# A change to a kernel

A Trainium2 kernel in raw Bass. Each change is traced through the code before it is run; then its result is given, and at the end why.

## The inputs

The reference program's inputs, by name, type and shape:

~~~text
x: float32 [16, 128, 256]
ctx_2048: float32 [16, 128, 256]
mask_BxS2_bk0: bool [16, 128]
L0_ffn_router_w: float32 [256, 16]
L0_ffn_router_b: float32 [16]
L0_ffn_expert_w: float32 [256, 256]
L0_ffn_expert_b: float32 [256]
L1_ffn_w_r: float32 [256]
L1_ffn_b_r: float32 []
L1_ffn_w1: float32 [256, 1024]
L1_ffn_b1: float32 [1024]
L1_ffn_w2: float32 [1024, 256]
L1_ffn_b2: float32 [256]
~~~

## The kernel

This version passes the check below. Parts that the changes do not touch are left out, as marked.

~~~python
from contextlib import ExitStack
import concourse.bass as bass
from concourse import mybir
F32 = mybir.dt.float32
BF16 = mybir.dt.bfloat16
I32 = mybir.dt.int32
U8 = mybir.dt.uint8
ALU = mybir.AluOpType
ACT = mybir.ActivationFunctionType
AX = mybir.AxisListType
P = 128
NB = 16
D = 256
NH = 8
C = P // NH
Q = 32
NU = NB // 2
STEPS = 2 * NH
NE = 16
KE = NB * P // NE
KT = P // 2
DF = 4 * D
NF = DF // P
NG = 4
EPS = 1e-5
MASKED = -1e30
SLOTS = 3
QROWS = 6 * C
SROWS = QROWS + 2
BITS_A_TURN = 5
SEARCH_BITS = 30
def build_program(nc, x, ctx_2048, mask, router_w, router_b, expert_w, expert_b,
                  w_r, b_r, w1, b1, w2, b2, out):
    with ExitStack() as stack:
        def sb(name, shape, dt=F32):
            return stack.enter_context(nc.sbuf_tensor(name, shape, dt))
        def bank(name):
            return stack.enter_context(nc.psum_tensor(name, [P, 512], F32))
        def sem(name):
            return stack.enter_context(nc.semaphore(name))
        q_parts_dram = nc.dram_tensor("q_parts_dram", (NU, 3, C, NH, 2 * D), BF16, kind="Internal").ap()
        k_parts_dram = nc.dram_tensor("k_parts_dram", (NU, 3, C, NH, 2 * D), BF16, kind="Internal").ap()
        xs = sb("xs", [P, NB, D])
        ctx = sb("ctx", [P, NB, D])
        ctx_stage = sb("ctx_stage", [P, 2, D])
        x_stage = sb("x_stage", [P, 2, D])
        x_new = sb("x_new", [P, 2, D])
        x_new3 = sb("x_new3", [P, 2, D])
        vt = sb("vt", [P, NB, 2, P])
        values_ones = sb("values_ones", [P, 2, 2, NH // 2, 2, Q])
        y = sb("y", [P, NB, D])
        q_stack = sb("q_stack", [P, SLOTS, NH, 2, D], BF16)
        k_stack = sb("k_stack", [P, SLOTS, NH, 2, D], BF16)
        probs = sb("probs", [P, 4, 512])
        mv0 = sb("mv0", [P, 2, 2])
        st = sb("st", [P, 2, 6])
        var16 = sb("var16", [P, 2])
        rstd_q = sb("rstd_q", [P, 2])
        minus_half = sb("minus_half", [P, 2])
        qn = sb("qn", [P, 2, D])
        q_rest = sb("q_rest", [P, 2 * D])
        q_parts = sb("q_parts", [P, 3, 2 * D], BF16)
        k_rest = sb("k_rest", [P, 2 * D])
        k_parts = sb("k_parts", [P, 3, 2 * D], BF16)
        row_max = sb("row_max", [P, 2, 2, NH])
        neg_max = sb("neg_max", [NH, 2, 2, D], BF16)
        low = sb("low", [P, 1])
        high = sb("high", [P, 1])
        num_low = sb("num_low", [P, 2, D])
        sum_high = sb("sum_high", [P, 2, D])
        numer = sb("numer", [P, 2, D])
        denom = sb("denom", [P, 2, D])
        denom_inv = sb("denom_inv", [P, 2, D])
        denom_own = sb("denom_own", [P, 2, D])
        mv = sb("mv", [P, 2, 2])
        var_eps = sb("var_eps", [P, 2])
        rstd = sb("rstd", [P, 2])
        xn = sb("xn", [P, 2, D])
        xnt = sb("xnt", [P, 2, 2, P])
        wr_moving = sb("wr_moving", [P, 2, D + NE])
        eb_rows = sb("eb_rows", [P, D + NE])
        logits = sb("logits", [P, NB, NE])
        lg_max = sb("lg_max", [P, NB])
        lg_sum = sb("lg_sum", [P, NB])
        lg_inv = sb("lg_inv", [P, NB])
        st_probs = sb("st_probs", [P, 2, P])
        ident = sb("ident", [P, P])
        ident_bf = sb("ident_bf", [P, P], BF16)
        earlier = sb("earlier", [P, P])
        same_expert = sb("same_expert", [P, P], BF16)
        earlier_batch = sb("earlier_batch", [P, P], BF16)
        batch_of = sb("batch_of", [P, NH])
        free_i = sb("free_i", [P, P], I32)
        part_i = sb("part_i", [P, 1], I32)
        work_i = sb("work_i", [P, P], I32)
        work_p = sb("work_p", [P, 2], I32)
        half_i = sb("half_i", [P, 1], I32)
        free_f = sb("free_f", [P, P])
        part_f = sb("part_f", [P, 1])
        free_lo = sb("free_lo", [P, P])
        free_hi = sb("free_hi", [P, P])
        part_lo = sb("part_lo", [P, 1])
        part_hi = sb("part_hi", [P, 1])
        ones = sb("ones", [P, P])
        ones_bf = sb("ones_bf", [2, 2 * D], BF16)
        junk = sb("junk", [P, 2, P])
        bits = sb("bits", [P, 2], I32)
        thr = sb("thr", [P, 1], I32)
        cand = sb("cand", [P, 1], I32)
        taken = sb("taken", [P, 1], I32)
        count = sb("count", [P, 1], BF16)
        above = sb("above", [P, 2, P])
        equal = sb("equal", [P, 2, P])
        running = sb("running", [P, 2, P])
        totals = sb("totals", [P, 2], BF16)
        base = sb("base", [P, 2])
        need = sb("need", [P, 1])
        gated = sb("gated", [P, 2, P])
        gate = sb("gate", [P, NB])
        mask_u8 = sb("mask_u8", [P, NB, P], U8)
        mask_bias = sb("mask_bias", [1, NB, P], BF16)
        valid = sb("valid", [P, NB])
        sc_max = sb("sc_max", [P, 2])
        sc_bias = sb("sc_bias", [P, 2])
        sc_sum = sb("sc_sum", [P, 2])
        sc_inv = sb("sc_inv", [P, 2])
        sc_coef = sb("sc_coef", [P, 2])
        attn = sb("attn", [P, 2, P])
        attn_t = sb("attn_t", [P, 2, P])
        st3 = sb("st3", [P, 2, 6])
        mv3 = sb("mv3", [P, 2, 2])
        var_eps3 = sb("var_eps3", [P, 2])
        rstd3 = sb("rstd3", [P, 2])
        z = sb("z", [P, 2, D])
        z_work = sb("z_work", [P, 2, D])
        wr_rows = sb("wr_rows", [P, D])
        br_rows = sb("br_rows", [P, 1])
        score0 = sb("score0", [P, 2])
        score = sb("score", [P, 2])
        rank_gt = sb("rank_gt", [P, 2])
        rank_eq = sb("rank_eq", [P, 2])
        rank = sb("rank", [P, 2])
        cmp_work = sb("cmp_work", [P, 2, P])
        pick = sb("pick", [P, 2, KT])
        pick_bf = sb("pick_bf", [P, NB, KT], BF16)
        zg = q_stack[:, 0].rearrange("p h b n -> p (h b n)").bitcast(F32).rearrange("p (k t) -> p k t", k=2)
        w1s = k_stack[:, 0].rearrange("p h b n -> p (h b n)").bitcast(F32).rearrange("p (k f) -> p k f", k=2)
        w2s = k_stack[:, 1].rearrange("p h b n -> p (h b n)").bitcast(F32).rearrange("p (k n) -> p k n", k=NF)
        b1s = sb("b1s", [P, NF])
        b2_rows = sb("b2_rows", [P, D])
# ... lines 151 to 157 left out
        t0_bank = bank("t0_bank")
        t1_bank = bank("t1_bank")
        c_bank, d_bank = score_bank, scoret_bank
        hid_bank, y_bank, put_bank = pv_bank, t0_bank, [t1_bank, t0_bank]
        pick_t_psum = t1_bank[:, 0:P // 2].bitcast(BF16)
        names = """passed kept w_ones x_loaded ctx_loaded staged parts_written stacks_loaded w_small w_big mask_loaded consts_dma
        iota_done ident_done consts_done ones_done k_high k_rest k_mid k_split q_ready q_high q_rest q_mid q_split stats_q var_q root_q
        var1 root1 values_ready even_taken div_step bn1
        scores_ready max_done scorest_ready exp_done pv_done max_t ctx_t vt_done neg_hi neg_done
        x1_done stats1 xn_ready xn_t xnt_copied yw_ready yw_done
        bn_q sh_exp st_t st_copied cand_ready counted totalled gt_counted gt_total eq_counted eq_total gated_ready gate_t gate_done
        c_bn c_stats c_var c_root c_xn c_xn_t c_xnt c_scores c_max c_bias c_exp c_attn_t c_attnt c_coef c_read c_x3
        d_bn d_stats d_var d_root d_z d_dot d_score d_rank d_row d_pick d_pickbf d_gath d_zg
# ... lines 171 to 174 left out
        def is_first(u):
            return isinstance(u, int) and u == 0
        def is_n(u, n):
            return isinstance(u, int) and u == n
        def wait_apart(eng, semaphore, value):
            eng.wait_ge(semaphore, value)
            eng.sem_inc(s["passed"], 1)
        @block.sync
        def _(sp):
            x_rows = x.rearrange("b c n -> c b n")
            ctx_rows = ctx_2048.rearrange("b c n -> c b n")
            def load_stage(u):
                if not is_first(u):
                    sp.wait_ge(s["ctx_t"], u)
                    sp.wait_ge(s["k_split"], u)
                    sp.wait_ge(s["q_split"], u)
                sp.dma_start(ctx_stage[:, :, :], ctx_rows[:, bass.ds(2 * u, 2), :]).then_inc(s["staged"], 16)
                sp.dma_start(x_stage[:, :, :], x_rows[:, bass.ds(2 * u, 2), :]).then_inc(s["staged"], 16)
            def write_k_parts(u):
                sp.wait_ge(s["k_split"], u + 1)
                for part in range(3):
                    sp.dma_start(k_parts_dram[u, part].rearrange("d h n -> h d n"),
                                 k_parts[:, part, :]).then_inc(s["parts_written"], 16)
            def write_q_parts(u):
                sp.wait_ge(s["q_split"], u + 1)
                for part in range(3):
                    sp.dma_start(q_parts_dram[u, part].rearrange("d h n -> h d n"),
                                 q_parts[:, part, :]).then_inc(s["parts_written"], 16)
            def load_stacks(u, reused):
# ... lines 204 to 216 left out
                sp.dma_start(k_to[5 * C:6 * C], k_rows[0:C]).then_inc(s["stacks_loaded"], 16)
                sp.dma_start(q_to[0:3 * C], q_rows[0:1].to_broadcast([3, C, n])).then_inc(s["stacks_loaded"], 16)
                sp.dma_start(q_to[3 * C:5 * C], q_rows[1:2].to_broadcast([2, C, n])).then_inc(s["stacks_loaded"], 16)
                sp.dma_start(q_to[5 * C:6 * C], q_rows[2]).then_inc(s["stacks_loaded"], 16)
            def load_neg_max(u, i):
                wait_apart(sp, s["neg_done"], 2 * u + i + 1)
                for part in range(2):
                    sp.dma_start(q_stack[QROWS + part:QROWS + part + 1, u % SLOTS, :, i, :],
                                 neg_max[:, i, part, :]).then_inc(neg_loaded[i], 16)
            def load_small():
                for half in range(2):
                    sp.dma_start(wr_moving[:, half, 0:D], expert_w[half * P:(half + 1) * P, :]).then_inc(s["w_small"], 16)
                    sp.dma_start(wr_moving[:, half, D:D + NE], router_w[half * P:(half + 1) * P, :]).then_inc(s["w_small"], 16)
                for dst, row in ((eb_rows[:, 0:D], expert_b), (eb_rows[:, D:D + NE], router_b),
                                 (wr_rows[:, :], w_r), (b2_rows[:, :], b2)):
                    sp.dma_start(dst, row.rearrange("(a n) -> a n", a=1).to_broadcast([P, row.shape[0]])).then_inc(s["w_small"], 16)
                sp.dma_start(br_rows[:, :], b_r.to_broadcast([P, 1])).then_inc(s["w_small"], 16)
                with nc.allow_non_contiguous_dma(reason="1024 single biases, one per partition and block"):
                    sp.dma_start(b1s[:, :], b1.rearrange("(k p) -> p k", p=P)).then_inc(s["w_big"], 16)
            load_stage(0)
            sp.dma_start(mask_u8[:, :, :], mask.rearrange("(a b) m -> a b m", a=1).to_broadcast([P, NB, P])).then_inc(s["mask_loaded"], 16)
            sp.wait_ge(s["ones_done"], 1)
            sp.dma_start(k_stack[QROWS:SROWS].rearrange("p s h b n -> p (s h) (b n)"),
                         ones_bf[:, :].unsqueeze(1).to_broadcast([2, SLOTS * NH, 2 * D])).then_inc(s["w_ones"], 16)
            write_k_parts(0)
            write_q_parts(0)
# ... lines 243 to 251 left out
            def unit(u, more_stage, more_parts, more_max, reused):
                load_neg_max(u, 1)
                if more_parts:
                    write_k_parts(u + 2)
                    write_q_parts(u + 2)
                    if more_stage:
                        load_stage(u + 3)
                    load_stacks(u + 2, reused)
                if more_max:
                    load_neg_max(u + 1, 0)
            unit(0, True, True, True, False)
            unit(1, True, True, True, True)
            with sp.Fori(2, NU - 3) as u:
                unit(u, True, True, True, True)
            unit(NU - 3, False, True, True, True)
# ... lines 267 to 271 left out
            def store(t):
                sp.wait_ge(s["f_out"], 2 * t + 2)
                sp.dma_start(out.rearrange("b t n -> t b n")[:, bass.ds(2 * t, 2), :],
                             out_rows[:, bass.ds(2 * t, 2), :]).then_inc(s["out_stored"], 16)
            with sp.Fori(0, NU) as t:
                store(t)
            sp.wait_ge(s["out_stored"], 16 * NU)
        @block.gpsimd
        def _(pool):
            pool.iota(free_i[:, :], pattern=[[1, P]], base=0, channel_multiplier=0).then_inc(s["iota_done"], 1)
            pool.wait_ge(s["iota_done"], 1)
            pool.iota(part_i[:, :], pattern=[[0, 1]], base=0, channel_multiplier=1).then_inc(s["iota_done"], 1)
            pool.wait_ge(s["ones_done"], 1)
            def rest_k(u):
                wait_apart(pool, s["k_high"], u + 1)
                pool.tensor_tensor(k_rest[:, :], ctx_stage[:, :, :].rearrange("p b n -> p (b n)"), k_parts[:, 0, :],
                                   ALU.subtract).then_inc(s["k_rest"], 1)
            def low_k(u):
                wait_apart(pool, s["k_mid"], u + 1)
                pool.tensor_tensor(k_parts[:, 2, :], k_rest[:, :], k_parts[:, 1, :], ALU.subtract).then_inc(s["k_split"], 1)
            def rest_q(u):
                wait_apart(pool, s["q_high"], u + 1)
                pool.tensor_tensor(q_rest[:, :], qn[:, :, :].rearrange("p b n -> p (b n)"), q_parts[:, 0, :],
                                   ALU.subtract).then_inc(s["q_rest"], 1)
            def low_q(u):
                wait_apart(pool, s["q_mid"], u + 1)
                pool.tensor_tensor(q_parts[:, 2, :], q_rest[:, :], q_parts[:, 1, :], ALU.subtract).then_inc(s["q_split"], 1)
            def inverse_root(dst, variance, work, factor, known, summed, ready, n):
                wait_apart(pool, s[known], n + 1)
                pool.tensor_scalar(work, variance, EPS, factor, ALU.add, ALU.mult).then_inc(s[summed], 1)
                wait_apart(pool, s[summed], n + 1)
                pool.tensor_tensor(dst, work, minus_half[:, 0:dst.shape[1]], ALU.pow).then_inc(s[ready], 1)
            def root_q(u):
                inverse_root(rstd_q[:, :], mv0[:, :, 1], var16[:, :], float(C), "stats_q", "var_q", "root_q", u)
            def root_rows(b, i):
                inverse_root(rstd[:, i:i + 1], mv[:, i, 1:2], var_eps[:, i:i + 1], 1.0, "stats1", "var1", "root1", b)
            def keep_rows(rows, b, i):
                pool.tensor_copy(xs[:, b, :], rows[:, i, :]).then_inc(s["kept"], 1)
            def fill_values(b, u, i, first):
                if not first:
                    pool.wait_ge(s["pv_done"], NH * (b - 1))
                wait_apart(pool, s["vt_done"], u + 1)
                for odd in range(2):
                    from_ = vt[:, b, :, :].rearrange("p k (q o c) -> p k q o c", q=NH // 2, o=2)[:, :, :, odd, :]
                    ins = pool.tensor_copy(values_ones[:, i, :, :, odd, odd * C:odd * C + C], from_)
                ins.then_inc(s["values_ready"], 1)
# ... lines 318 to 347 left out
            def c_roots(t):
                for i in range(2):
                    inverse_root(rstd[:, i:i + 1], mv[:, i, 1:2], var_eps[:, i:i + 1], 1.0,
                                 "c_stats", "c_var", "c_root", 2 * t + i)
# ... lines 352 to 372 left out
        def _(dve):
# ... lines 374 to 378 left out
            k = [0]
            def link(ins):
                k[0] += 1
                ins.then_inc(s["consts_done"], 1)
                dve.wait_ge(s["consts_done"], k[0])
            dve.tensor_copy(free_f[:, :], free_i[:, :])
            link(dve.tensor_copy(part_f[:, :], part_i[:, :]))
            dve.tensor_scalar(ident[:, :], free_f[:, :], part_f[:, 0:1], None, ALU.is_equal).then_inc(s["ident_done"], 1)
            dve.wait_ge(s["ident_done"], 1)
            def stats_q(u):
                if not is_first(u):
                    dve.wait_ge(s["q_split"], u)
                dve.wait_ge(s["staged"], 32 * (u + 1))
                for i in range(2):
                    dve.bn_stats(st[:, i, :], x_stage[:, i, :]).then_inc(s["bn_q"], 1)
                wait_apart(dve, s["bn_q"], 2 * u + 2)
                dve.bn_aggr(mv0[:, 0, :], st[:, 0, :])
                dve.bn_aggr(mv0[:, 1, :], st[:, 1, :]).then_inc(s["stats_q"], 1)
# ... lines 397 to 400 left out
            link(dve.tensor_scalar(work_p[:, 0:1], part_i[:, :], 15, None, ALU.bitwise_and))
            link(dve.tensor_scalar(work_p[:, 1:2], part_i[:, :], 4, None, ALU.logical_shift_right))
            dve.tensor_copy(free_lo[:, :], work_i[:, :])
            dve.tensor_copy(part_lo[:, :], work_p[:, 0:1])
            link(dve.tensor_scalar(half_i[:, :], work_p[:, 1:2], 1, None, ALU.bitwise_and))
            link(dve.tensor_copy(high[:, :], half_i[:, :]))
            dve.tensor_scalar(low[:, :], high[:, :], -1.0, 1.0, ALU.mult, ALU.add)
            link(dve.tensor_copy(part_hi[:, :], work_p[:, 1:2]))
            link(dve.tensor_scalar(work_i[:, :], free_i[:, :], 4, None, ALU.logical_shift_right))
            link(dve.tensor_copy(free_hi[:, :], work_i[:, :]))
            dve.tensor_scalar(batch_of[:, :], free_f[:, 0:NH], part_hi[:, 0:1], None, ALU.is_equal)
            link(dve.tensor_scalar(same_expert[:, :], free_lo[:, :], part_lo[:, 0:1], None, ALU.is_equal))
            link(dve.scalar_tensor_tensor(earlier_batch[:, :], free_hi[:, :], part_hi[:, 0:1], same_expert[:, :],
                                          ALU.is_gt, ALU.mult))
            n_consts = k[0]
            def maximum(step, b, h, i, first_h):
                if first_h:
                    dve.wait_ge(s["max_t"], b - 1)
                dve.wait_ge(s["scores_ready"], step + 1)
                dve.tensor_reduce(row_max[:, i, :, h], score_bank[h % 2][:, :].rearrange("p (m n) -> p m n", m=2),
                                  AX.X, ALU.max).then_inc(s["max_done"], 1)
            def neg_low(b, i):
                dve.wait_ge(s["neg_hi"], b + 1)
                dve.scalar_tensor_tensor(neg_max[:, i, 1, :], t0_bank[0:NH, 0:D], -1.0, neg_max[:, i, 0, :],
                                         ALU.mult, ALU.subtract).then_inc(s["neg_done"], 1)
            def scale_q(u):
                dve.wait_ge(s["root_q"], u + 1)
                for i in range(2):
                    ins = dve.tensor_scalar(qn[:, i, :], x_stage[:, i, :], mv0[:, i, 0:1], rstd_q[:, i:i + 1],
                                            ALU.subtract, ALU.mult)
                ins.then_inc(s["q_ready"], 1)
            def gather_parts(b, i):
                odd_heads = pv_bank[i][:, D:2 * D]
                dve.wait_ge(s["even_taken"], b + 1)
                dve.scalar_tensor_tensor(denom[:, i, :], odd_heads, low[:, 0:1], sum_high[:, i, :],
                                         ALU.mult, ALU.add).then_inc(s["div_step"], 1)
                dve.scalar_tensor_tensor(numer[:, i, :], odd_heads, high[:, 0:1], num_low[:, i, :],
                                         ALU.mult, ALU.add).then_inc(s["div_step"], 1)
            def invert(b, i):
                dve.wait_ge(s["div_step"], 5 * b + 1)
                dve.reciprocal(denom_inv[:, i, :], denom[:, i, :]).then_inc(s["div_step"], 1)
            def bring_over(b, i):
                wait_apart(dve, s["div_step"], 5 * b + 3)
                dve.stream_shuffle(out=denom_own[:, i, :], in_=denom_inv[:, i, :],
                                   mask=[(n + C) % Q for n in range(Q)]).then_inc(s["div_step"], 1)
                dve.wait_ge(s["div_step"], 5 * b + 4)
                dve.tensor_tensor(numer[:, i, :], numer[:, i, :], denom_own[:, i, :], ALU.mult).then_inc(s["div_step"], 1)
            def add_x1(b, i, first):
                dve.wait_ge(s["div_step"], 5 * b + 5)
                if is_n(b, 0):
                    dve.wait_ge(s["x_loaded"], 16)
                if not first:
                    dve.wait_ge(s["kept"], b - 1)
                dve.tensor_tensor(x_new[:, i, :], numer[:, i, :], xs[:, b, :], ALU.add).then_inc(s["x1_done"], 1)
                dve.wait_ge(s["x1_done"], b + 1)
                dve.bn_stats(st3[:, i, :], x_new[:, i, :]).then_inc(s["bn1"], 1)
                wait_apart(dve, s["bn1"], b + 1)
                dve.bn_aggr(mv[:, i, :], st3[:, i, :]).then_inc(s["stats1"], 1)
            def scale_rows(b, i, first):
                if not first:
                    dve.wait_ge(s["xn_t"], b - 1)
                dve.wait_ge(s["root1"], b + 1)
                dve.tensor_scalar(xn[:, i, :], x_new[:, i, :], mv[:, i, 0:1], rstd[:, i:i + 1],
                                  ALU.subtract, ALU.mult).then_inc(s["xn_ready"], 1)
            def take_yw(b):
                dve.wait_ge(s["yw_ready"], b + 1)
                if is_n(b, 0):
                    dve.wait_ge(s["w_small"], 16 * 9)
                dve.tensor_tensor(y[:, b, :], t1_bank[:, 0:D], eb_rows[:, 0:D], ALU.add)
                dve.tensor_tensor(logits[:, b, :], t1_bank[:, D:D + NE], eb_rows[:, D:D + NE], ALU.add).then_inc(s["yw_done"], 1)
            def unit(u, first, second, last, parts, more_parts):
                a, b = 2 * u - 1, 2 * u
# ... lines 473 to 522 left out
            dve.wait_ge(s["mask_loaded"], 16)
            dve.tensor_scalar(mask_bias[:, :, :], mask_u8[0:1, :, :], -1.0, -MASKED, ALU.add, ALU.mult)
            dve.tensor_reduce(valid[:, :], mask_u8[:, :, :], AX.X, ALU.max)
            stats_q(1)
            split_first(1)
            for j in range(2):
                maximum(j, 0, j, 0, False)
            with dve.Fori(1, NH // 2) as q:
                for j in range(2):
                    dve.wait_ge(s["scores_ready"], 2 * q + j + 1)
                    dve.tensor_reduce(row_max[:, 0, :, 2 * q + j],
                                      score_bank[j][:, :].rearrange("p (m n) -> p m n", m=2),
                                      AX.X, ALU.max).then_inc(s["max_done"], 1)
            neg_low(0, 0)
            with dve.Fori(0, NH // 2) as q:
                for j in range(2):
                    dve.wait_ge(s["scores_ready"], NH + 2 * q + j + 1)
                    dve.tensor_reduce(row_max[:, 1, :, 2 * q + j],
                                      score_bank[j][:, :].rearrange("p (m n) -> p m n", m=2),
                                      AX.X, ALU.max).then_inc(s["max_done"], 1)
            stats_q(2)
            unit(0, True, False, False, True, True)
            unit(1, False, True, False, True, True)
            with dve.Fori(2, NU - 3) as u:
                unit(u, False, False, False, True, True)
            unit(NU - 3, False, False, False, True, False)
            unit(NU - 2, False, False, False, False, False)
            unit(NU - 1, False, False, True, False, False)
            gather_parts(NB - 1, 1)
            invert(NB - 1, 1)
            bring_over(NB - 1, 1)
            add_x1(NB - 1, 1, False)
            take_yw(NB - 2)
            scale_rows(NB - 1, 1, False)
            take_yw(NB - 1)
            k[0] = n_consts
            dve.wait_ge(s["yw_done"], NB)
            link(dve.tensor_reduce(lg_max[:, :], logits[:, :, :], AX.X, ALU.max))
            dve.tensor_tensor(logits[:, :, :], logits[:, :, :], lg_max[:, :].unsqueeze(2).to_broadcast([P, NB, NE]),
                              ALU.subtract).then_inc(s["sh_exp"], 1)
            dve.wait_ge(s["sh_exp"], 2)
            link(dve.tensor_reduce(lg_sum[:, :], logits[:, :, :], AX.X, ALU.add))
            link(dve.reciprocal(lg_inv[:, :], lg_sum[:, :]))
            dve.tensor_tensor(logits[:, :, :], logits[:, :, :], lg_inv[:, :].unsqueeze(2).to_broadcast([P, NB, NE]),
                              ALU.mult).then_inc(s["sh_exp"], 1)
            link(dve.memset(thr[:, :], 0))
            dve.memset(cand[:, :], 1 << (SEARCH_BITS - 1))
            dve.memset(bits[:, 0:1], 1 << (SEARCH_BITS - 1))
            link(dve.memset(bits[:, 1:2], 1 << (SEARCH_BITS - 2)))
            dve.wait_ge(s["st_t"], 1)
            link(dve.tensor_copy(st_probs[:, :, :], t0_bank[:, 0:2 * P].rearrange("p (g t) -> p g t", g=2)))
            with dve.Fori(0, SEARCH_BITS // BITS_A_TURN) as turn:
                for n in (turn * BITS_A_TURN + r for r in range(BITS_A_TURN)):
                    dve.tensor_scalar(junk[:, :, :], st_probs[:, :, :], cand[:, :].bitcast(F32), None, ALU.is_ge, ALU.add,
                                      accum_out=count[:, :]).then_inc(s["counted"], 1)
                    dve.wait_ge(s["totalled"], n + 1)
                    dve.scalar_tensor_tensor(taken[:, :], t1_bank[:, 0:1], float(KE), bits[:, 0:1],
                                             ALU.is_ge, ALU.mult).then_inc(s["cand_ready"], 1)
                    dve.wait_ge(s["cand_ready"], 3 * n + 1)
                    dve.scalar_tensor_tensor(cand[:, :], taken[:, :], thr[:, 0:1], bits[:, 1:2],
                                             ALU.bitwise_or, ALU.bitwise_or).then_inc(s["cand_ready"], 1)
                    dve.wait_ge(s["cand_ready"], 3 * n + 2)
                    dve.tensor_tensor(thr[:, :], thr[:, :], taken[:, :], ALU.bitwise_or)
                    dve.tensor_scalar(bits[:, :], bits[:, :], 1, None, ALU.logical_shift_right).then_inc(s["cand_ready"], 1)
            dve.wait_ge(s["cand_ready"], 3 * SEARCH_BITS)
            threshold = thr[:, :].bitcast(F32)
            dve.tensor_scalar(above[:, :, :], st_probs[:, :, :], threshold, None, ALU.is_gt, ALU.add,
                              accum_out=count[:, :]).then_inc(s["counted"], 1)
            link(dve.tensor_scalar(equal[:, :, :], st_probs[:, :, :], threshold, None, ALU.is_equal))
            for g in range(2):
                link(dve.tensor_tensor_scan(running[:, g, :], ones[:, :], equal[:, g, :], 0.0, ALU.mult, ALU.add))
            dve.tensor_copy(totals[:, :], running[:, :, P - 1]).then_inc(s["eq_counted"], 1)
            dve.wait_ge(s["gt_total"], 1)
            dve.wait_ge(s["eq_total"], 1)
            link(dve.tensor_scalar(need[:, :], t1_bank[:, 1:2], -1.0, float(KE), ALU.mult, ALU.add))
            link(dve.tensor_copy(base[:, :], t1_bank[:, 2:4]))
            link(dve.tensor_tensor(base[:, 1:2], t1_bank[:, 4:5], base[:, 1:2], ALU.add))
            for g in range(2):
                link(dve.tensor_scalar(running[:, g, :], running[:, g, :], base[:, g:g + 1], need[:, 0:1], ALU.add, ALU.is_le))
            link(dve.tensor_tensor(equal[:, :, :], equal[:, :, :], running[:, :, :], ALU.mult))
            link(dve.tensor_tensor(above[:, :, :], above[:, :, :], equal[:, :, :], ALU.add))
            dve.tensor_tensor(gated[:, :, :], above[:, :, :], st_probs[:, :, :], ALU.mult).then_inc(s["gated_ready"], 1)
            dve.wait_ge(s["gate_t"], 1)
            link(dve.tensor_copy(gate[:, :], t0_bank[:, 0:NB]))
            def c_stats(b, i, first):
                if first:
                    dve.wait_ge(s["kept"], NB)
                else:
                    dve.wait_ge(s["c_x3"], b - 1)
                dve.scalar_tensor_tensor(x_new[:, i, :], y[:, b, :], gate[:, bass.ds(b, 1)], xs[:, b, :],
                                         ALU.mult, ALU.add).then_inc(s["c_bn"], 1)
                dve.wait_ge(s["c_bn"], 2 * b + 1)
                dve.bn_stats(st[:, i, :], x_new[:, i, :]).then_inc(s["c_bn"], 1)
                wait_apart(dve, s["c_bn"], 2 * b + 2)
                dve.bn_aggr(mv[:, i, :], st[:, i, :]).then_inc(s["c_stats"], 1)
            def c_scale(b, i, first):
                if not first:
                    dve.wait_ge(s["c_xn_t"], b - 1)
                dve.wait_ge(s["c_root"], b + 1)
                dve.tensor_scalar(xn[:, i, :], x_new[:, i, :], mv[:, i, 0:1], rstd[:, i:i + 1],
                                  ALU.subtract, ALU.mult).then_inc(s["c_xn"], 1)
            def d_scale(b, i, first):
                if not first:
                    dve.wait_ge(s["d_gath"], b - 1)
                dve.wait_ge(s["d_root"], b + 1)
                dve.tensor_scalar(z[:, i, :], x_new3[:, i, :], mv3[:, i, 0:1], rstd3[:, i:i + 1],
                                  ALU.subtract, ALU.mult).then_inc(s["d_z"], 1)
            def c_max(b, i):
                dve.wait_ge(s["c_scores"], b + 1)
                dve.tensor_reduce(sc_max[:, i:i + 1], c_bank[i][:, 256:384], AX.X, ALU.max).then_inc(s["c_max"], 1)
                dve.wait_ge(s["c_max"], b + 1)
                dve.tensor_scalar(sc_bias[:, i:i + 1], sc_max[:, i:i + 1], -(D ** -0.5), None,
                                  ALU.mult).then_inc(s["c_bias"], 1)
            def c_add(b, i, first):
                dve.wait_ge(s["c_exp"], b + 1)
                dve.reciprocal(sc_inv[:, i:i + 1], sc_sum[:, i:i + 1]).then_inc(s["c_coef"], 1)
                dve.wait_ge(s["c_coef"], 2 * b + 1)
                dve.tensor_tensor(sc_coef[:, i:i + 1], sc_inv[:, i:i + 1], valid[:, bass.ds(b, 1)],
                                  ALU.mult).then_inc(s["c_coef"], 1)
                dve.wait_ge(s["c_coef"], 2 * b + 2)
                dve.wait_ge(s["c_read"], b + 1)
                if not first:
                    dve.wait_ge(s["kept"], NB + b - 1)
                dve.scalar_tensor_tensor(x_new3[:, i, :], c_bank[i][:, 0:D], sc_coef[:, i:i + 1], x_new[:, i, :],
                                         ALU.mult, ALU.add).then_inc(s["c_x3"], 1)
            def d_stats(b, i):
                dve.wait_ge(s["c_x3"], b + 1)
                dve.bn_stats(st3[:, i, :], x_new3[:, i, :]).then_inc(s["d_bn"], 1)
                wait_apart(dve, s["d_bn"], b + 1)
                dve.bn_aggr(mv3[:, i, :], st3[:, i, :]).then_inc(s["d_stats"], 1)
            def d_score(b, i):
                dve.wait_ge(s["d_z"], b + 1)
                dve.tensor_tensor_reduce(out=z_work[:, i, :], in0=z[:, i, :], in1=wr_rows[:, :], scale=1.0, scalar=0.0,
                                         op0=ALU.mult, op1=ALU.add, accum_out=score0[:, i:i + 1]).then_inc(s["d_dot"], 1)
                dve.wait_ge(s["d_dot"], b + 1)
                dve.tensor_tensor(score[:, i:i + 1], score0[:, i:i + 1], br_rows[:, :], ALU.add).then_inc(s["d_score"], 1)
            def d_pick(b, i, first):
                row = d_bank[i][:, 0:P]
                dve.wait_ge(s["d_row"], b + 1)
                dve.tensor_scalar(cmp_work[:, i, :], row, score[:, i:i + 1], None, ALU.is_gt, ALU.add,
                                  accum_out=rank_gt[:, i:i + 1]).then_inc(s["d_rank"], 1)
                dve.wait_ge(s["d_rank"], 3 * b + 1)
                dve.scalar_tensor_tensor(cmp_work[:, i, :], row, score[:, i:i + 1], earlier[:, :], ALU.is_equal, ALU.mult,
                                         accum_out=rank_eq[:, i:i + 1]).then_inc(s["d_rank"], 1)
                dve.wait_ge(s["d_rank"], 3 * b + 2)
                dve.tensor_tensor(rank[:, i:i + 1], rank_gt[:, i:i + 1], rank_eq[:, i:i + 1], ALU.add).then_inc(s["d_rank"], 1)
                dve.wait_ge(s["d_rank"], 3 * b + 3)
                if not first:
                    dve.wait_ge(s["d_gath"], b - 1)
                    dve.wait_ge(s["d_pickbf"], b - 1)
                dve.tensor_scalar(pick[:, i, :], free_f[:, 0:KT], rank[:, i:i + 1], None, ALU.is_equal).then_inc(s["d_pick"], 1)
            def f_take(t, first):
                if not first:
                    dve.wait_ge(s["f_sc"], 2 * t)
                dve.wait_ge(s["f_y"], t + 1)
                dve.tensor_tensor(taken_out[:, :], y_bank[:, 0:D], b2_rows[:, :], ALU.add).then_inc(s["f_taken"], 1)
            def f_add(b, i):
                dve.wait_ge(s["kept"], NB + b + 1)
                dve.wait_ge(s["f_sc"], b + 1)
                dve.tensor_tensor(out_rows[:, b, :], put_bank[i][:, 0:D], xs[:, b, :],
                                  ALU.add).then_inc(s["f_out"], 1)
            def turn(v, c, d, f, o, more_c):
                for i in range(2):
# ... lines 686 to 718 left out
            turn(2, True, True, True, False, True)
            with dve.Fori(3, NU - 1) as v:
                turn(v, True, True, True, True, True)
            turn(NU - 1, True, True, True, True, False)
# ... lines 723 to 726 left out
        def _(act):
            def exponential(t, j, first):
                act.wait_ge(s["scorest_ready"], t + 1)
                if not first:
                    act.wait_ge(s["pv_done"], t - 3)
                act.activation(probs[:, j % 4, :], scoret_bank[j % 2][:, :], ACT.Exp).then_inc(s["exp_done"], 1)
            def neg_high(b, u, i):
                act.wait_ge(s["max_t"], b + 1)
                if not is_first(u):
                    act.wait_ge(neg_loaded[i], 32 * u)
                act.mul(neg_max[:, i, 0, :], t0_bank[0:NH, 0:D], -1.0).then_inc(s["neg_hi"], 1)
            def take_vt(u):
                act.wait_ge(s["ctx_t"], u + 1)
                act.copy(vt[:, bass.ds(2 * u, 2), :, :].rearrange("p b k c -> p (b k c)"),
                         t0_bank[:, :]).then_inc(s["vt_done"], 1)
            def high_k(u):
                if not is_first(u):
                    act.wait_ge(s["parts_written"], 96 * u)
                act.wait_ge(s["staged"], 32 * (u + 1))
                act.copy(k_parts[:, 0, :], ctx_stage[:, :, :].rearrange("p b n -> p (b n)")).then_inc(s["k_high"], 1)
            def mid_k(u):
                act.wait_ge(s["k_rest"], u + 1)
                act.copy(k_parts[:, 1, :], k_rest[:, :]).then_inc(s["k_mid"], 1)
            def high_q(u):
                act.wait_ge(s["q_ready"], u + 1)
                act.copy(q_parts[:, 0, :], qn[:, :, :].rearrange("p b n -> p (b n)")).then_inc(s["q_high"], 1)
            def mid_q(u):
                act.wait_ge(s["q_rest"], u + 1)
                act.copy(q_parts[:, 1, :], q_rest[:, :]).then_inc(s["q_mid"], 1)
            def take_even(b, i, first):
                act.wait_ge(s["pv_done"], NH * (b + 1))
                if not first:
                    act.wait_ge(s["div_step"], 5 * (b - 1))
                act.mul(sum_high[:, i, :], pv_bank[i][:, 0:D], high[:, 0:1])
                act.mul(num_low[:, i, :], pv_bank[i][:, 0:D], low[:, 0:1]).then_inc(s["even_taken"], 1)
            def take_xnt(b, i, first):
                act.wait_ge(s["xn_t"], b + 1)
                if not first:
                    act.wait_ge(s["yw_ready"], b - 1)
                act.copy(xnt[:, i].rearrange("p k t -> p (k t)"), t1_bank[:, 0:D]).then_inc(s["xnt_copied"], 1)
            high_k(0)
            mid_k(0)
# ... lines 769 to 819 left out
            def turn(v, c, d, f):
                if c:
# ... lines 822 to 826 left out
                    for i in range(2):
# ... lines 828 to 831 left out
                        act.activation(attn[:, i, :], c_bank[i][:, 256:384], ACT.Exp, bias=sc_bias[:, i:i + 1],
                                       scale=D ** -0.5, accum_out=sc_sum[:, i:i + 1]).then_inc(s["c_exp"], 1)
                    for i in range(2):
                        act.wait_ge(s["c_attn_t"], 2 * v + i + 1)
# ... lines 836 to 859 left out
            turn(2, True, True, True)
            with act.Fori(3, NU) as v:
                turn(v, True, True, True)
            turn(NU, False, True, True)
            turn(NU + 1, False, False, True)
        @block.tensor
        def _(pe):
            def scores(step, u, b_in, h, free):
                if free is not None:
                    pe.wait_ge(s["max_done"], free)
                slot = u % SLOTS
                for m in range(2):
                    ins = pe.matmul(score_bank[h % 2][:, m * D:(m + 1) * D],
                                    q_stack[0:QROWS, slot, h, b_in, m * P:(m + 1) * P],
                                    k_stack[0:QROWS, slot, h, b_in, :], start=True, stop=True)
                ins.then_inc(s["scores_ready"], 1)
            def scores_t(t, u, j, free):
                b_in, h = j // NH, j % NH
                if free:
                    pe.wait_ge(s["exp_done"], t - 1)
                if h == 0:
                    pe.wait_ge(neg_loaded[b_in], 32 * (u + 1))
                slot = u % SLOTS
                for k in range(2):
                    ins = pe.matmul(scoret_bank[j % 2][:, k * D:(k + 1) * D],
                                    k_stack[0:SROWS, slot, h, b_in, k * P:(k + 1) * P],
                                    q_stack[0:SROWS, slot, h, b_in, :], start=True, stop=True)
                ins.then_inc(s["scorest_ready"], 1)
# ... lines 888 to 900 left out
            def max_t(b, i):
                pe.wait_ge(s["max_done"], NH * (b + 1))
                for m in range(2):
                    ins = pe.transpose(t0_bank[0:NH, m * P:(m + 1) * P], row_max[:, i, m, :], ident[:, :])
                ins.then_inc(s["max_t"], 1)
            def ctx_t(u):
                pe.wait_ge(s["staged"], 32 * (u + 1))
                for i in range(2):
                    for k in range(2):
                        ins = pe.transpose(t0_bank[:, (2 * i + k) * P:(2 * i + k + 1) * P],
                                           ctx_stage[:, i, k * P:(k + 1) * P], ident[:, :])
                ins.then_inc(s["ctx_t"], 1)
            def xn_t(b, i):
                pe.wait_ge(s["xn_ready"], b + 1)
                for k in range(2):
                    ins = pe.transpose(t1_bank[:, k * P:(k + 1) * P], xn[:, i, k * P:(k + 1) * P], ident[:, :])
                ins.then_inc(s["xn_t"], 1)
            def yw(b, i):
                pe.wait_ge(s["xnt_copied"], b + 1)
                for k in range(2):
                    ins = pe.matmul(t1_bank[:, 0:D + NE], xnt[:, i, k, :], wr_moving[:, k, :],
                                    start=(k == 0), stop=(k == 1))
                ins.then_inc(s["yw_ready"], 1)
# ... lines 924 to 928 left out
            pe.wait_ge(s["stacks_loaded"], 96)
            scores(0, 0, 0, 0, None)
            scores(1, 0, 0, 1, None)
            for step in range(2, STEPS):
                scores(step, 0, step // NH, step % NH, step - 1)
# ... lines 934 to 952 left out
                        max_t(2 * u + 1, 1)
                    if j == 1 and not first:
                        if not second:
                            pe.wait_ge(s["yw_done"], 2 * u - 2)
                        xn_t(2 * u - 2, 0)
                    if j == 5 and not first:
                        if second:
                            pe.wait_ge(s["w_small"], 16 * 9)
                        yw(2 * u - 2, 0)
                    if j == 4 and parts:
                        pe.wait_ge(s["neg_done"], 2 * u + 2)
                        ctx_t(u + 2)
                    if j == 9 and not last:
                        if parts:
                            pe.wait_ge(s["vt_done"], u + 3)
                        else:
                            pe.wait_ge(s["neg_done"], 2 * u + 2)
                        max_t(2 * u + 2, 0)
                    if j == 9 and not first:
                        pe.wait_ge(s["yw_done"], 2 * u - 1)
                        xn_t(2 * u - 1, 1)
                    if j == 12 and not first:
                        yw(2 * u - 1, 1)
            unit(0, True, False, False, True)
            unit(1, False, True, False, True)
            with pe.Fori(2, NU - 2) as u:
                unit(u, False, False, False, True)
            unit(NU - 2, False, False, False, False)
            unit(NU - 1, False, False, True, False)
            for i in range(2):
                b = NB - 2 + i
                pe.wait_ge(s["yw_done"], b)
                xn_t(b, i)
                yw(b, i)
            pe.wait_ge(s["sh_exp"], 3)
            for g in range(2):
                ins = pe.transpose(t0_bank[:, g * P:(g + 1) * P],
                                   logits[:, NH * g:NH * (g + 1), :].rearrange("p b e -> p (b e)"), ident[:, :])
            ins.then_inc(s["st_t"], 1)
            with pe.Fori(0, SEARCH_BITS // BITS_A_TURN) as turn:
                for n in (turn * BITS_A_TURN + r for r in range(BITS_A_TURN)):
                    pe.wait_ge(s["counted"], n + 1)
                    pe.matmul(t1_bank[:, 0:1], same_expert[:, :], count[:, :], start=True, stop=True).then_inc(s["totalled"], 1)
            pe.wait_ge(s["counted"], SEARCH_BITS + 1)
            pe.matmul(t1_bank[:, 1:2], same_expert[:, :], count[:, :], start=True, stop=True).then_inc(s["gt_total"], 1)
            pe.wait_ge(s["eq_counted"], 1)
            pe.matmul(t1_bank[:, 2:4], earlier_batch[:, :], totals[:, :], start=True, stop=True)
            pe.matmul(t1_bank[:, 4:5], same_expert[:, :], totals[:, 0:1], start=True, stop=True).then_inc(s["eq_total"], 1)
            pe.wait_ge(s["gated_ready"], 1)
            for g in range(2):
                ins = pe.matmul(t0_bank[:, NH * g:NH * (g + 1)], gated[:, g, :], batch_of[:, :], start=True, stop=True)
            ins.then_inc(s["gate_t"], 1)
            def hidden(t, h):
                for k in range(2):
                    ins = pe.matmul(hid_bank[h // 4][:, (h % 4) * P:(h % 4 + 1) * P], w1s[:, k, h * P:(h + 1) * P],
                                    zg[:, k, bass.ds(P * t, P)], start=(k == 0), stop=(k == 1))
                ins.then_inc(s["f_h"], 1)
            def turn(v, c, d, f, o):
                t = v - 2
                if c:
                    for i in range(2):
                        b = 2 * v + i
                        pe.wait_ge(s["c_xn"], b + 1)
                        if not is_n(v, 0):
                            pe.wait_ge(s["c_x3"], b - 1)
                        for k in range(2):
                            ins = pe.transpose(c_bank[i][:, k * P:(k + 1) * P], xn[:, i, k * P:(k + 1) * P], ident[:, :])
                        ins.then_inc(s["c_xn_t"], 1)
                if f:
                    if is_n(v, 2):
                        pe.wait_ge(s["w_big"], 16 * 3)
                    pe.wait_ge(s["d_zg"], 2 * t + 2)
                    if not is_n(v, 2):
                        pe.wait_ge(s["f_gelu"], NF * t)
                    for h in range(0, 4):
                        hidden(t, h)
                if c:
                    for i in range(2):
                        b = 2 * v + i
                        pe.wait_ge(s["c_xnt"], b + 1)
                        for k in range(2):
                            pe.matmul(c_bank[i][:, 256:384], xnt[:, i, k, :], vt[:, b, k, :],
                                      start=(k == 0), stop=False)
                        ins = pe.matmul(c_bank[i][:, 256:384], ones_bf[0:1, 0:P], mask_bias[:, b, :], start=False, stop=True)
                        ins.then_inc(s["c_scores"], 1)
                if o:
                    pe.wait_ge(s["f_taken"], t)
# ... lines 1040 to 1043 left out
                if d:
                    for i in range(2):
                        b = 2 * v - 2 + i
                        pe.wait_ge(s["d_score"], b + 1)
                        if not is_n(v, 1):
                            pe.wait_ge(s["d_zg"], b - 1)
                        pe.transpose(d_bank[i][:, 0:P], score[:, i:i + 1].to_broadcast([P, P]), ident[:, :]).then_inc(s["d_row"], 1)
                if f:
                    for h in range(4, 6):
# ... lines 1053 to 1087 left out
            turn(2, True, True, True, False)
            with pe.Fori(3, NU) as v:
                turn(v, True, True, True, True)
            turn(NU, False, True, True, True)
            turn(NU + 1, False, False, True, True)
            turn(NU + 2, False, False, False, True)
_INS = ['x', 'ctx_2048', 'mask_BxS2_bk0', 'L0_ffn_router_w', 'L0_ffn_router_b', 'L0_ffn_expert_w',
        'L0_ffn_expert_b', 'L1_ffn_w_r', 'L1_ffn_b_r', 'L1_ffn_w1', 'L1_ffn_b1', 'L1_ffn_w2', 'L1_ffn_b2']
_OUTS = [((16, 128, 256), 'float32')]
def kernel(**inputs):
    import numpy as _np
    import concourse.bacc as _bacc
    from concourse import mybir as _mybir
    from concourse.bass_utils import run_bass_kernel_spmd as _run
    nc = _bacc.Bacc("TRN2", target_bir_lowering=False, num_devices=1)
    arrays, args = {}, []
    for name in _INS:
# ... lines 1105 to 1108 left out
        args.append(nc.dram_tensor(f"in_{name}_dram", a.shape, _mybir.dt.from_np(a.dtype), kind="ExternalInput").ap())
    for i, (shape, dtype) in enumerate(_OUTS):
        dt = _mybir.dt.from_np(_np.dtype(dtype))
        args.append(nc.dram_tensor(f"out_{i}_dram", shape, dt, kind="ExternalOutput").ap())
# ... lines 1113 to 1116 left out
~~~

## The check

Each version is built for the chip and then run in the instruction-level simulator with its race detector on. The run must end, and the outputs must be finite and agree with the reference within bounds. A version can fail by a data race, a semaphore race, a deadlock, NaN or inf, wrong values, a read of memory that it has not written, or a refusal by the build. The simulator fills memory that was never written with NaN and refuses most reads of bytes that still belong to an earlier tile.

## Change 1, to the kernel above

~~~diff
--- before.py
+++ after.py
@@ -27,8 +27,8 @@
 SLOTS = 3
 QROWS = 6 * C
 SROWS = QROWS + 2
-BITS_A_TURN = 5
-SEARCH_BITS = 30
+DIGITS = 15
+DIGITS_A_TURN = 5
 def build_program(nc, x, ctx_2048, mask, router_w, router_b, expert_w, expert_b,
                   w_r, b_r, w1, b1, w2, b2, out):
     with ExitStack() as stack:
@@ -104,11 +104,13 @@
         ones = sb("ones", [P, P])
         ones_bf = sb("ones_bf", [2, 2 * D], BF16)
         junk = sb("junk", [P, 2, P])
-        bits = sb("bits", [P, 2], I32)
+        trial = sb("trial", [P, 2, 3], I32)
         thr = sb("thr", [P, 1], I32)
-        cand = sb("cand", [P, 1], I32)
+        cand = sb("cand", [P, 3], I32)
         taken = sb("taken", [P, 1], I32)
-        count = sb("count", [P, 1], BF16)
+        count = sb("count", [P, 3], BF16)
+        reached = sb("reached", [P, 3])
+        digit = sb("digit", [P, 1])
         above = sb("above", [P, 2, P])
         equal = sb("equal", [P, 2, P])
         running = sb("running", [P, 2, P])
@@ -566,37 +568,43 @@
             dve.tensor_tensor(logits[:, :, :], logits[:, :, :], lg_inv[:, :].unsqueeze(2).to_broadcast([P, NB, NE]),
                               ALU.mult).then_inc(s["sh_exp"], 1)
             link(dve.memset(thr[:, :], 0))
-            dve.memset(cand[:, :], 1 << (SEARCH_BITS - 1))
-            dve.memset(bits[:, 0:1], 1 << (SEARCH_BITS - 1))
-            link(dve.memset(bits[:, 1:2], 1 << (SEARCH_BITS - 2)))
+            dve.memset(trial[:, 0, :], 4 ** (DIGITS - 1))
+            for n in range(3):
+                dve.memset(cand[:, n:n + 1], (n + 1) * 4 ** (DIGITS - 1))
+                ins = dve.memset(trial[:, 1, n:n + 1], (n + 1) * 4 ** (DIGITS - 2))
+            link(ins)
             dve.wait_ge(s["st_t"], 1)
             link(dve.tensor_copy(st_probs[:, :, :], t0_bank[:, 0:2 * P].rearrange("p (g t) -> p g t", g=2)))
-            with dve.Fori(0, SEARCH_BITS // BITS_A_TURN) as turn:
-                for n in (turn * BITS_A_TURN + r for r in range(BITS_A_TURN)):
-                    dve.tensor_scalar(junk[:, :, :], st_probs[:, :, :], cand[:, :].bitcast(F32), None, ALU.is_ge, ALU.add,
-                                      accum_out=count[:, :]).then_inc(s["counted"], 1)
+            with dve.Fori(0, DIGITS // DIGITS_A_TURN) as turn:
+                for n in (turn * DIGITS_A_TURN + r for r in range(DIGITS_A_TURN)):
+                    for m in range(3):
+                        ins = dve.tensor_scalar(junk[:, :, :], st_probs[:, :, :], cand[:, m:m + 1].bitcast(F32), None,
+                                                ALU.is_ge, ALU.add, accum_out=count[:, m:m + 1])
+                    ins.then_inc(s["counted"], 1)
                     dve.wait_ge(s["totalled"], n + 1)
-                    dve.scalar_tensor_tensor(taken[:, :], t1_bank[:, 0:1], float(KE), bits[:, 0:1],
-                                             ALU.is_ge, ALU.mult).then_inc(s["cand_ready"], 1)
-                    dve.wait_ge(s["cand_ready"], 3 * n + 1)
-                    dve.scalar_tensor_tensor(cand[:, :], taken[:, :], thr[:, 0:1], bits[:, 1:2],
+                    dve.scalar_tensor_tensor(reached[:, :], t1_bank[:, 0:3], float(KE), trial[:, 0, :],
+                                             ALU.is_ge, ALU.mult, accum_out=digit[:, :]).then_inc(s["cand_ready"], 1)
+                    dve.wait_ge(s["cand_ready"], 4 * n + 1)
+                    dve.tensor_copy(taken[:, :], digit[:, :]).then_inc(s["cand_ready"], 1)
+                    dve.wait_ge(s["cand_ready"], 4 * n + 2)
+                    dve.scalar_tensor_tensor(cand[:, :], trial[:, 1, :], thr[:, 0:1], taken[:, 0:1].to_broadcast([P, 3]),
                                              ALU.bitwise_or, ALU.bitwise_or).then_inc(s["cand_ready"], 1)
-                    dve.wait_ge(s["cand_ready"], 3 * n + 2)
+                    dve.wait_ge(s["cand_ready"], 4 * n + 3)
                     dve.tensor_tensor(thr[:, :], thr[:, :], taken[:, :], ALU.bitwise_or)
-                    dve.tensor_scalar(bits[:, :], bits[:, :], 1, None, ALU.logical_shift_right).then_inc(s["cand_ready"], 1)
-            dve.wait_ge(s["cand_ready"], 3 * SEARCH_BITS)
+                    dve.tensor_scalar(trial[:, :, :], trial[:, :, :], 2, None, ALU.logical_shift_right).then_inc(s["cand_ready"], 1)
+            dve.wait_ge(s["cand_ready"], 4 * DIGITS)
             threshold = thr[:, :].bitcast(F32)
             dve.tensor_scalar(above[:, :, :], st_probs[:, :, :], threshold, None, ALU.is_gt, ALU.add,
-                              accum_out=count[:, :]).then_inc(s["counted"], 1)
+                              accum_out=count[:, 0:1]).then_inc(s["counted"], 1)
             link(dve.tensor_scalar(equal[:, :, :], st_probs[:, :, :], threshold, None, ALU.is_equal))
             for g in range(2):
                 link(dve.tensor_tensor_scan(running[:, g, :], ones[:, :], equal[:, g, :], 0.0, ALU.mult, ALU.add))
             dve.tensor_copy(totals[:, :], running[:, :, P - 1]).then_inc(s["eq_counted"], 1)
             dve.wait_ge(s["gt_total"], 1)
             dve.wait_ge(s["eq_total"], 1)
-            link(dve.tensor_scalar(need[:, :], t1_bank[:, 1:2], -1.0, float(KE), ALU.mult, ALU.add))
-            link(dve.tensor_copy(base[:, :], t1_bank[:, 2:4]))
-            link(dve.tensor_tensor(base[:, 1:2], t1_bank[:, 4:5], base[:, 1:2], ALU.add))
+            link(dve.tensor_scalar(need[:, :], t1_bank[:, 3:4], -1.0, float(KE), ALU.mult, ALU.add))
+            link(dve.tensor_copy(base[:, :], t1_bank[:, 4:6]))
+            link(dve.tensor_tensor(base[:, 1:2], t1_bank[:, 6:7], base[:, 1:2], ALU.add))
             for g in range(2):
                 link(dve.tensor_scalar(running[:, g, :], running[:, g, :], base[:, g:g + 1], need[:, 0:1], ALU.add, ALU.is_le))
             link(dve.tensor_tensor(equal[:, :, :], equal[:, :, :], running[:, :, :], ALU.mult))
@@ -989,15 +997,15 @@
                 ins = pe.transpose(t0_bank[:, g * P:(g + 1) * P],
                                    logits[:, NH * g:NH * (g + 1), :].rearrange("p b e -> p (b e)"), ident[:, :])
             ins.then_inc(s["st_t"], 1)
-            with pe.Fori(0, SEARCH_BITS // BITS_A_TURN) as turn:
-                for n in (turn * BITS_A_TURN + r for r in range(BITS_A_TURN)):
+            with pe.Fori(0, DIGITS // DIGITS_A_TURN) as turn:
+                for n in (turn * DIGITS_A_TURN + r for r in range(DIGITS_A_TURN)):
                     pe.wait_ge(s["counted"], n + 1)
-                    pe.matmul(t1_bank[:, 0:1], same_expert[:, :], count[:, :], start=True, stop=True).then_inc(s["totalled"], 1)
-            pe.wait_ge(s["counted"], SEARCH_BITS + 1)
-            pe.matmul(t1_bank[:, 1:2], same_expert[:, :], count[:, :], start=True, stop=True).then_inc(s["gt_total"], 1)
+                    pe.matmul(t1_bank[:, 0:3], same_expert[:, :], count[:, :], start=True, stop=True).then_inc(s["totalled"], 1)
+            pe.wait_ge(s["counted"], DIGITS + 1)
+            pe.matmul(t1_bank[:, 3:4], same_expert[:, :], count[:, 0:1], start=True, stop=True).then_inc(s["gt_total"], 1)
             pe.wait_ge(s["eq_counted"], 1)
-            pe.matmul(t1_bank[:, 2:4], earlier_batch[:, :], totals[:, :], start=True, stop=True)
-            pe.matmul(t1_bank[:, 4:5], same_expert[:, :], totals[:, 0:1], start=True, stop=True).then_inc(s["eq_total"], 1)
+            pe.matmul(t1_bank[:, 4:6], earlier_batch[:, :], totals[:, :], start=True, stop=True)
+            pe.matmul(t1_bank[:, 6:7], same_expert[:, :], totals[:, 0:1], start=True, stop=True).then_inc(s["eq_total"], 1)
             pe.wait_ge(s["gated_ready"], 1)
             for g in range(2):
                 ins = pe.matmul(t0_bank[:, NH * g:NH * (g + 1)], gated[:, g, :], batch_of[:, :], start=True, stop=True)
~~~

### Trace

1. The diff, hunk by hunk.
 - Constants: `BITS_A_TURN`/`SEARCH_BITS` (5, 30) give way to `DIGITS = 15`, `DIGITS_A_TURN = 5`.
 - Buffers: `bits` becomes `trial` [P,2,3] I32. `cand` and `count` grow to 3 columns. `reached` [P,3] and `digit` [P,1] are new, both F32.
 - Vector search: new memsets, three counts a trip, four `cand_ready` increments a trip, a shift by 2. `above` counts into `count[:, 0:1]`. `need` and `base` read `t1_bank` columns 3, 4:6 and 6.
 - Tensor search: the trip matmul writes `t1_bank[:, 0:3]`, later ones columns 3, 4:6 and 6. The `counted` wait is now `DIGITS + 1`.

2. Initial values. `trial[:, 0, :]` is 4^14 in all columns, `cand` is 1, 2, 3 times 4^14, and `trial[:, 1, n]` is (n+1)·4^13. The largest is 3·2^28, exact in fp32 as well as int32. The memsets write disjoint columns. Only the last is linked, but all sit on one Vector queue, which the Trainium skill (PSUM page) calls strict FIFO. The next consumer comes after that link and another for `st_probs`. The number of `link` calls is unchanged: one for `thr`, one for the last memset, so later `consts_done` values stay as they were.

3. Arithmetic of a trip. Each column m of `count` holds per-partition numbers of probabilities at or above `cand[:, m]`. The maximum is 2·128 = 256, exact in BF16. The matmul with `same_expert` sums them into fp32 columns 0:3. `reached` is (total ≥ 128)·4^(14−n), and `digit` sums three columns: 0, 1, 2 or 3 times 4^(14−n). Totals fall as candidates rise, so that sum is exactly the largest digit reached. A power of four times at most 3 is exact in F32, and `taken` converts it exactly to I32.

4. Trips by hand. Trip 0: after the digit, `cand[m] = (m+1)·4^13 | thr(0) | taken`, then `thr = taken`, then `trial` shifts by 2 to 4^13 and (m+1)·4^12. Trip 7: the digit weight is 4^7 and the next candidates use 4^6; `thr` holds only higher digits, so OR equals addition. Trip 14: weight 1, row 1 is (m+1)>>2 = 0, so the last `cand` is simply `thr | taken` and is never used. Fifteen digits cover bits 29 to 0, the same 30 bits as before. The loop takes 15 // 5 = 3 turns of 5, with no remainder.

5. Semaphores. `counted` is raised once a trip, by the third count only. Could the matmul read columns 0 or 1 early? The third increment follows the two earlier instructions in the same FIFO, and `gather_parts` with `invert` already depends on ordered increments by the engine (`div_step` 5b+1 is met by the first of two unwaited instructions). After 15 trips `counted` is 15; `above` makes it 16, matching `DIGITS + 1`. `cand_ready`: the four increments are on `reached`, `taken`, `cand` and the shift; the waits are 4n+1, 4n+2, 4n+3 and at the end 60 = 4·15. At n=0 they are 1, 2, 3; at n=14, 57, 58, 59. `totalled` rises to 15 and is waited at n+1. No cycle forms.

6. Reads after writes on the Vector queue. The skill's VectorE page warns that the drain does not protect such reads without a semaphore. `digit` → `taken` is closed by the 4n+1 wait, `taken` → `cand` by 4n+2, and `cand` → next trip's counts by 4n+3. The in-place `thr` and `trial` updates come after 4n+3, when the `cand` instruction has finished reading both. `thr` and `trial` are next read after the `totalled` wait of the following trip, which needs `counted` from a later Vector instruction. That closes them.

7. The three counts write all of `junk` one after another, with no wait between. Is that a race? Nothing in the printed code reads `junk`, and the three instructions are issued on one in-order engine with the same output pattern, so the later write follows the earlier one element for element. The VectorE page describes the gap between instructions as covering the output hazard, though it also says an instruction not held starts earlier; its measured failure is a read after a write. `d_pick` does place a `d_rank` wait between two writes of `cmp_work`, which leaves some doubt about how strictly the checker treats same-engine overwrites. The in-order queue answers it, with that residue.

8. Cross-engine reuse. Overwriting `count` in trip n+1 comes after `totalled` n+1, so the matmul has finished reading. `above` overwrites column 0 after `totalled` 15. Matmul n+1 overwrites columns 0:3 only after `counted` n+2, which sits behind the Vector read of columns 0:3. Column 3 is written after `counted` 16, when the last PSUM read of the loop is complete. `need` and `base` read the bank only after both `gt_total` and `eq_total`, so no bank collision arises. Every matmul has `start=True`: per the PSUM page this clears bits, not data, so column 3 survives the matmuls into 4:6 and 6. Writer and reader columns agree: 3:4, 4:6, 6:7.

9. Operand legality. `reached` takes one PSUM tensor and one SBUF tensor, within the PSUM page's limit of one PSUM input. fp32 with I32 in one `scalar_tensor_tensor` occurred in the removed line too, with `bits`, and `accum_out` on this instruction is used in `d_pick`. The `cand` instruction uses I32 throughout, with a [P,1] scalar and a zero-step broadcast as second tensor; shapes are all [P,3]. `cand[:, m:m+1].bitcast(F32)` keeps the element size. The matmul moving operand is BF16 [P,3] against BF16 `same_expert`. `accum_out` in BF16 was already present. SBUF growth is a few dozen bytes per partition before padding; the total cannot be formed because declarations are left out.

10. Leftover names. No printed line still uses `bits`, `SEARCH_BITS` or `BITS_A_TURN`. The left-out parts cannot be inspected, but nothing printed points to a use there.

11. Weighing. Values, counters and column layout agree across the two engines. The riskiest new access is the repeated unwaited write of `junk`, closed by the single FIFO Vector queue and the absence of a reader; next is the matmul read of `count` columns 0 and 1, closed by `ins.then_inc(s["counted"], 1)` on the third count. The forecast is that the version passes, with a data race on `junk` as the main alternative.

Verdict before the run: it passes the check (chance of passing: 80 in 100).

### Result

The version failed with a data race.

~~~text
RaceCondition: Single-core race (core 0)
WRITE(junk) without proper synchronization with prior op WRITE(junk) which is DVE instruction #416, but this WRITE is only synchronized with DVE instructions through #415.
Prior Instruction I-1588 : DVE TensorScalarPtr out=[dt.float32@junk_set:[[256, 128], [1, 256]], dt.bfloat16@count_set:[[3, 128], [1, 1]]] in=[dt.float32@st_probs_set:[[256, 128], [1, 256]], dt.float32@cand_set:[[3, 128], [1, 1]]] op0=AluOpType.is_ge reverse0=False op1=AluOpType.add reverse1=False apply_transpose=False is_tensor_scalar_addr=False is_scalar_tensor_tensor=False is_tensor_tensor_scan=False negate_second_output=False 
Current Instruction I-1589 : DVE TensorScalarPtr out=[dt.float32@junk_set:[[256, 128], [1, 256]], dt.bfloat16@count_set+1:[[3, 128], [1, 1]]] in=[dt.float32@st_probs_set:[[256, 128], [1, 256]], dt.float32@cand_set+1:[[3, 128], [1, 1]]] op0=AluOpType.is_ge reverse0=False op1=AluOpType.add reverse1=False apply_transpose=False is_tensor_scalar_addr=False is_scalar_tensor_tensor=False is_tensor_tensor_scan=False negate_second_output=False 
~~~

## Trying a fix

Step 7 named this overwrite but wrongly dismissed it: prior I-1588, DVE #416, writes `junk` and `count` column 0; current I-1589, column 1, is synchronized only through #415. Queue order does not suffice. Each count needs its own scratch: `equal` and `running` stay idle until the search ends, costing nothing.

~~~diff
--- before.py
+++ after.py
@@ -579,5 +579,5 @@
                 for n in (turn * DIGITS_A_TURN + r for r in range(DIGITS_A_TURN)):
                     for m in range(3):
-                        ins = dve.tensor_scalar(junk[:, :, :], st_probs[:, :, :], cand[:, m:m + 1].bitcast(F32), None,
+                        ins = dve.tensor_scalar((junk, equal, running)[m][:, :, :], st_probs[:, :, :], cand[:, m:m + 1].bitcast(F32), None,
                                                 ALU.is_ge, ALU.add, accum_out=count[:, m:m + 1])
                     ins.then_inc(s["counted"], 1)
~~~

Within a trip the three outputs are now disjoint. Between trips, `totalled` follows the matmul that waited for the third count, so each scratch is reused behind a wait. The real writes of `equal` and `running` follow `cand_ready` 60. No SBUF or semaphore count changes. The remaining risks are an unseen use of those buffers in a left-out line and a second fault in the mixed I32 and F32 `reached` or `cand` instruction; both look small. Chance of passing: 87 in 100.

The patched version passed the check.

The check passes, so the three overlapping writes are gone and no second fault shows; the patched version was not run on a chip. The patch cures the fault: the counts write disjoint buffers, with no wait added. It gives up no part of the change, but ties `equal` and `running` to the search. That both are idle until then rests on the printed lines. No other printed place needs mending.

## Why change 1 failed

The rule comes from the message: two overlapping writes by Vector instructions need a wait or an explicit drain between them, and queue order does not count. It does not reach two matmuls of one row tile on the Tensor queue: the two matmuls in `yw` write the same columns of `t1_bank` with no wait between. Before the change each trip wrote `junk` once, and the next write came after `dve.wait_ge(s["totalled"], n + 1)`. Only the checker objects: no printed line reads `junk`, and the counts go to separate columns, so nothing in the printed lines depends on which write lands last. The left-out lines cannot be inspected for a reader. The chip case was not run.

The trace in hindsight. Step 7 reached the right pair and closed it wrongly: "the later write follows the earlier one element for element". It also leaned on the VectorE page's drain, though that page calls the drain a start-to-start gap and no data-visibility fence.

The absence of a reader makes the result harmless; it does not order two writes.

The evidence was quoted in the same step. In `d_pick`, `dve.wait_ge(s["d_rank"], 3 * b + 1)` stands between two writes of `cmp_work`. The second instruction reads `row`, `score` and `earlier`, and nothing that the first wrote, so among the printed operands that wait serves only the overwrite. Step 7 left it as "some doubt", and step 11 ranked the same access as riskiest and still forecast a pass.

The other counts hold, and the patched version passes with them: 15 trips, `counted` 16, `cand_ready` 60, and columns 3, 4:6 and 6.

To carry over. When one Vector instruction becomes several, check every output that they share, a throwaway elementwise result included. Each overlapping write needs a wait, an explicit drain or its own buffer for this checker, even if nothing reads it.
